# A change to a kernel

A Trainium2 kernel in Tile for eight cores. Each change is traced through the code before it is run; then its result is given, and at the end why.

## The inputs

From the reference program:

~~~python
kernel_name = 'mk_xattn_ffn_d1_seqx_r4_634ee4'
~~~

The reference program's inputs, by name, type and shape, before any split over the cores:

~~~text
x: bfloat16 [16, 128, 1024]
ctx_4096: bfloat16 [16, 128, 1024]
L0_xattn_Wq_d: bfloat16 [1024, 128]
L0_xattn_W_qk: bfloat16 [128, 1024]
L0_xattn_Wkv_d: bfloat16 [1024, 64]
L0_xattn_Wv_u: bfloat16 [64, 1024]
L0_ffn_route_w: bfloat16 [8, 1024]
L0_ffn_A: bfloat16 [8, 16, 1024]
L0_ffn_Bw: bfloat16 [8, 1024, 16]
~~~

## The kernel

This version passes the check below.

~~~python
import concourse.tile as tile
from concourse import mybir, bass, masks
from concourse.libnrt import (
    PhysicalAddress,
    TRN2_NUM_CORES_PER_NODE as NODE,
    get_dma_mask_from_physical,
    logical_to_physical_core_id,
)
BF = mybir.dt.bfloat16
F32 = mybir.dt.float32
F32R = mybir.dt.float32r
U32 = mybir.dt.uint32
AF = mybir.ActivationFunctionType
ALU = mybir.AluOpType
AX = mybir.AxisListType
ENG = mybir.EngineType
ALL = ("core_a", "core_b", "hbm")
E = 1024
EPS = 1e-5
MU, NW = 136, 266
SCHEDULE = """
ident G
tx1A P 0
st0A V
tx0A P 1
st1A V
agA V
tc1A P 2
srmA G
bmA P 3
tc0A P 4
cs P 5
veA V
ex1A S
ex0A V
pwA G
wd G
ec1A S
ncs V
ec0A V
brA P 6
bmsA S
st1B S
cqA P 7
tA V
ckA P 0
cqTA V
st0B S
q0A P 1
q1A P 2
ckTA V
tx0B P 3
ssaB G
eq0A V
tx1B P 5
eq1A S
ex0B V
ex1B V
vA P 4 7
ssbB G
s0A P 6 0
ev1A S
pt P 1
ev0A S
z0A P 3 2
m00A V
m01A V
mnB P 5
tc0B P 7
srmB V
n00A P
veB V
s1A P 6 4
wm S
tc1B P 1
pwB G
bmB P 0
ec0B S
n01A P
cqB P 5
x00A S
m10A V
brB P 7
z1A P 3 6
m11A V
bmsB S
tB V
n10A P
a00A P 0
x01A S
cqTB V
ec1B S
r00A V
pb G
x10A S
a01A P 2
r01A V
u00A V
u01A V
n11A P
q0B P 4
wall N
a10A P 5
x11A S
eq0B S
ckB P 1
ckTB S
r10A V
a11A P 7
q1B P 3
y01A V
u10A V
y00A G
r11A V
s0B P 0 6
y10A G
eq1B S
ws P 2
yt0A P 4
u11A V
m01B V
s1B P 1 5
m00B V
w0A S
m10B V
y11A G
z0B P 7 3
ey0A S
yt1A P 6
w1A S
n00B P
sscA G
ey1A V
x00B S
h0A P 0
vB P 4 1
h1A P
ews S
m11B V
ev0B S
lgA V
n01B P
ssdA G
vfA V
x01B S
mxA V
z1B P 6 7
n10B P
rvA V
a00B P 2
miA V
rs0A P 5
rs1A P 4
gmA V
gA V
r00B V
whA V
x10B S
a01B P 0
wtA P 3
u00B V
r01B V
ev1B S
n11B P
ewtA V
a10B P 6
y00B V
u01B V
x11B S
r10B V
f1A P
f0A P
a11B P 2
o1A V
r11B V
y01B V
yt0B P 1
u11B V
o0A S
u10B V
y11B V
w0B S
ey0B S
y10B V
w1B S
yt1B P 3
sscB G
ey1B V
h0B P 0
ssdB G
h1B P
lgB V
rs1B P 7
rs0B P 4
vfB V
mxB V
rvB V
miB V
gmB V
gB V
whB V
wtB P 5
ewtB V
f0B P
o0B V
f1B P
o1B S
"""
def input_shard_spec():
    return {
        "x": (ALL, None, None),
        "ctx_4096": (ALL, None, None),
        "L0_ffn_route_w": (None, ALL),
        "L0_ffn_A": (None, None, ALL),
        "L0_ffn_Bw": (None, ALL, None),
    }
def phys(lg, parity):
    return logical_to_physical_core_id(lg, parity, trn_type="TRN2")
def flat(ap):
    return ap.rearrange("p a b -> p (a b)")
def kernel(tc, ins, outs):
    nc = tc.nc
    out = outs[0]
    x, ctx = ins["x"], ins["ctx_4096"]
    V, S, G, T = nc.vector, nc.scalar, nc.gpsimd, nc.tensor
    def copy(eng, dst, src):
        if eng == "S":
            S.copy(dst, src)
        else:
            {"V": V, "G": G}[eng].tensor_copy(dst, src)
    with tc.sbuf_pool(name="sb", bufs=1) as sb, tc.psum_pool(name="ps", bufs=1) as pp:
        def tl(name, shape, dt=F32):
            return sb.tile(list(shape), dt, name=name)
        xs = [tl(f"x{b}", [128, 1024], BF) for b in range(2)]
        cs = [tl(f"c{b}", [128, 1024], BF) for b in range(2)]
        wq = tl("wq", [128, 8, 128], BF)
        wkv = tl("wkv", [128, 8, 64], BF)
        wqk = tl("wqk", [128, 1024], BF)
        wv = tl("wv", [128, 512], BF)
        a_in = tl("a_in", [128, 128], BF)
        r_in = tl("r_in", [8, 128], BF)
        b_in = tl("b_in", [128, 8, 16], BF)
        wq_src = ins["L0_xattn_Wq_d"].rearrange("(h p c) l -> p h c l", h=2, c=4)
        wkv_src = ins["L0_xattn_Wkv_d"].rearrange("(h p c) l -> p h c l", h=2, c=4)
        ld = nc.sync.dma_start
        for h in range(2):
            ld(out=xs[0][:, 512 * h : 512 * h + 512], in_=x[0, :, 512 * h : 512 * h + 512])
        for h in range(2):
            ld(out=cs[0][:, 512 * h : 512 * h + 512], in_=ctx[0, :, 512 * h : 512 * h + 512])
        ld(out=wq[:].rearrange("p (h c) l -> p h (c l)", h=2), in_=wq_src.rearrange("p h c l -> p h (c l)"))
        ld(out=wkv[:].rearrange("p (h c) l -> p h (c l)", h=2), in_=wkv_src.rearrange("p h c l -> p h (c l)"))
        ld(out=wqk[:], in_=ins["L0_xattn_W_qk"][:, :])
        ld(out=xs[1][:], in_=x[1])
        ld(out=wv[0:64, :], in_=ins["L0_xattn_Wv_u"][:, 0:512])
        ld(out=wv[64:128, :], in_=ins["L0_xattn_Wv_u"][:, 512:1024])
        ld(out=r_in[:], in_=ins["L0_ffn_route_w"][:, :])
        ld(out=a_in[:], in_=ins["L0_ffn_A"].rearrange("e r d -> (e r) d"))
        ld(out=b_in[:], in_=ins["L0_ffn_Bw"].rearrange("e o r -> o e r"))
        ld(out=cs[1][:], in_=ctx[1])
        ident = tl("ident", [128, 128], BF)
        identr = tl("identr", [128, 128], F32R)
        ones = tl("ones", [128, 512], BF)
        pm = tl("pm", [128, 2], BF)
        half = tl("half", [128, 1])
        iota8 = tl("iota8", [128, 8], U32)
        warm = tl("warm", [128, 1])
        wkv2 = tl("wkv2", [128, 8, 2, 64], BF)
        ncs = tl("ncs", [128, 1])
        wmine = tl("wmine", [128, NW], BF)
        wall = tl("wall", [128, 8, NW], BF)
        wsm = tl("wsm", [128, 136])
        vt = [tl(f"vt{b}", [128, 16, 65], BF) for b in range(2)]
        recv = [[tl(f"recv{b}{h}", [128, 8, 512], BF) for h in range(2)] for b in range(2)]
        outt = [[tl(f"outt{b}{h}", [128, 512], BF) for h in range(2)] for b in range(2)]
        coll = tc.collective(
            replica_groups=[list(range(8))],
            shared_outs=[wall[:], *[recv[b][h][:] for b in range(2) for h in range(2)]],
            sems=5,
        )
        with coll as cc:
            class Stages:
                def __init__(s, b):
                    s.b = b
                    s.n = 0
                    t = lambda name, shape, dt=F32: tl(f"{name}{b}", shape, dt)
                    s.xT, s.cT, s.qT, s.yT = (t(n, [128, 8, 128], BF) for n in ("xT", "cT", "qT", "yT"))
                    s.stats, s.mv = t("stats", [128, 12]), t("mv", [128, 2])
                    s.sq, s.ss, s.ve, s.rs = t("sq", [128, 2]), t("ss", [128, 2]), t("ve", [128, 1]), t("rs", [128, 1], F32R)
                    s.mean = t("mean", [128, 1], F32R)
                    s.mb, s.t1 = t("mb", [128, 128]), t("tt", [128, 128])
                    s.cqT, s.ckT = t("cqT", [128, 128], BF), t("ckT", [128, 128], BF)
                    s.y1 = t("y1", [128, 1024], BF)
                    s.sq2, s.ss2, s.ve2, s.rv = t("sqb", [128, 2]), t("ssb", [128, 2]), t("veb", [128, 1]), t("rv", [128, 1])
                    s.t2, s.m8, s.i8, s.g = t("t2", [128, 136]), t("m8", [128, 8]), t("i8", [128, 8], U32), t("g", [128, 8])
                    s.gm, s.wh, s.whT = t("gm", [128, 1]), t("wh", [128, 8, 16], BF), t("whT", [128, 128], BF)
                    s.nm = {k: t("nm" + k, [128, 4], BF) for k in ("00", "01", "10", "11")}
                    s.ex = {k: t("ex" + k, [128, 4, 128], BF) for k in s.nm}
                    s.rc = {k: t("rc" + k, [128, 4, 1]) for k in s.nm}
                    s.un = {k: t("un" + k, [128, 4, 64], BF) for k in s.nm}
                    s.p = {}
                def bank(s, key, k, shape=(128, 512), dt=F32):
                    s.p[key] = pp.tile(list(shape), dt, name=f"p{key}_{s.b}", tag=f"bank{k}")
                    return s.p[key]
                def do_ident(s, e, bk):
                    pass
                do_wall = do_ident
                def do_cs(s, e, bk):
                    p = s.bank("cs", bk[0])
                    for c in range(8):
                        T.matmul(p[:, 0:1], lhsT=wq[:, c, :], rhs=ones[:, 0:1], start=c == 0, stop=c == 7)
                def do_ncs(s, e, bk):
                    V.tensor_scalar(out=ncs[:], in0=s.p["cs"][:, 0:1], scalar1=-1.0, scalar2=None, op0=ALU.mult)
                def do_wd(s, e, bk):
                    G.tensor_copy(wkv2[:], wkv[:].unsqueeze(2).to_broadcast([128, 8, 2, 64]))
                def do_pt(s, e, bk):
                    p = s.bank("pt", bk[0], (128, 264), BF)
                    T.transpose(p[:, 0:8], r_in[:], ident[0:8, 0:8])
                    T.transpose(p[:, 8:136], a_in[:], ident[:])
                    T.transpose(p[:, 136:264], flat(b_in[:]), ident[:])
                def do_wm(s, e, bk):
                    copy(e, wmine[:, 0:136], s.p["pt"][:, 0:136])
                    copy(e, wmine[:, 138:NW], s.p["pt"][:, 136:264])
                def do_pb(s, e, bk):
                    inc = cc.remote_dma_broadcast_einops(wall[:], wmine[:], remote_sem=cc.sems[4], repeat="R p f -> S p R f")
                    cc.wait_inc(cc.sems[4], inc, acquire=[wall[:]])
                def do_ws(s, e, bk):
                    p = s.bank("ws", bk[0])
                    for c in range(8):
                        T.matmul(p[:, 0:136], lhsT=ones[:, 0:128], rhs=wall[:, c, 0:136], start=c == 0, stop=c == 7)
                def do_ews(s, e, bk):
                    copy(e, wsm[:], s.p["ws"][:, 0:136])
                def trans(s, key, src, h, bk):
                    p = s.bank(key, bk[0], (128, 512), BF)
                    for c in range(4):
                        T.transpose(p[:, c * 128 : (c + 1) * 128], src[:, 512 * h + c : 512 * h + 512 : 4], ident[:])
                def do_tx(s, e, bk, h):
                    s.trans(f"tx{h}", xs[s.b], h, bk)
                def do_ex(s, e, bk, h):
                    copy(e, flat(s.xT[:, 4 * h : 4 * h + 4, :]), s.p[f"tx{h}"][:])
                def do_tc(s, e, bk, h):
                    s.trans(f"tc{h}", cs[s.b], h, bk)
                def do_ec(s, e, bk, h):
                    copy(e, flat(s.cT[:, 4 * h : 4 * h + 4, :]), s.p[f"tc{h}"][:])
                def do_st(s, e, bk, h):
                    src = xs[s.b][:, 512 * h : 512 * h + 512]
                    if e == "V":
                        V.bn_stats(out=s.stats[:, 6 * h : 6 * h + 6], in_=src)
                    else:
                        junk = tl(f"junk{s.b}{h}", [128, 512], BF)
                        S.activation(junk[:], src, AF.Square, accum_out=s.sq[:, h : h + 1])
                def do_ag(s, e, bk):
                    V.bn_aggr(out=s.mv[:], in_=s.stats[:])
                def sums(s, ss, sq, stage):
                    if stage == 0:
                        G.tensor_tensor(out=ss[:, 0:1], in0=sq[:, 0:1], in1=sq[:, 1:2], op=ALU.add)
                    else:
                        G.tensor_scalar(out=ss[:, 1:2], in0=ss[:, 0:1], scalar1=1.0 / E, scalar2=EPS, op0=ALU.mult, op1=ALU.add)
                def do_ssa(s, e, bk):
                    s.sums(s.ss, s.sq, 0)
                def do_ssb(s, e, bk):
                    s.sums(s.ss, s.sq, 1)
                def do_mn(s, e, bk):
                    p = s.bank("mn", bk[0])
                    for c in range(8):
                        T.matmul(p[:, 0:2], lhsT=s.xT[:, c, :], rhs=pm[:], start=c == 0, stop=c == 7)
                def do_srm(s, e, bk):
                    copy(e, s.mean[:], s.mv[:, 0:1] if s.b == 0 else s.p["mn"][:, 0:1])
                def var(s, dst, ss, p):
                    V.scalar_tensor_tensor(out=dst[:], in0=p[:, 1:2], scalar=p[:, 0:1], in1=ss[:, 1:2], op0=ALU.mult, op1=ALU.add)
                def do_ve(s, e, bk):
                    if s.b == 0:
                        V.tensor_scalar(out=s.ve[:], in0=s.mv[:, 1:2], scalar1=EPS, scalar2=None, op0=ALU.add)
                    else:
                        s.var(s.ve, s.ss, s.p["mn"])
                def do_pw(s, e, bk):
                    G.tensor_tensor(out=s.rs[:], in0=s.ve[:], in1=half[:], op=ALU.pow)
                def spread(s, key, col, bk):
                    p = s.bank(key, bk[0])
                    T.matmul(p[:, 0:128], lhsT=col[:].to_broadcast([128, 128]), rhs=identr[:], start=True, stop=True)
                def do_bm(s, e, bk):
                    s.spread("bm", s.mean, bk)
                def do_bms(s, e, bk):
                    copy(e, s.mb[:], s.p["bm"][:, 0:128])
                def do_br(s, e, bk):
                    s.spread("br", s.rs, bk)
                def do_cq(s, e, bk):
                    p = s.bank("cq", bk[0])
                    for c in range(8):
                        T.matmul(p[:, 0:128], lhsT=wq[:, c, :], rhs=s.xT[:, c, :], start=c == 0, stop=c == 7)
                def do_t(s, e, bk):
                    V.scalar_tensor_tensor(out=s.t1[:], in0=s.mb[:], scalar=ncs[:], in1=s.p["cq"][:, 0:128], op0=ALU.mult, op1=ALU.add)
                def do_cqT(s, e, bk):
                    V.tensor_tensor(out=s.cqT[:], in0=s.t1[:], in1=s.p["br"][:, 0:128], op=ALU.mult)
                def do_q(s, e, bk, h):
                    p = s.bank(f"q{h}", bk[0])
                    for i in range(4):
                        j = 128 * (4 * h + i)
                        T.matmul(p[:, i * 128 : i * 128 + 128], lhsT=wqk[:, j : j + 128], rhs=s.cqT[:], start=True, stop=True)
                def do_eq(s, e, bk, h):
                    copy(e, flat(s.qT[:, 4 * h : 4 * h + 4, :]), s.p[f"q{h}"][:])
                def do_ck(s, e, bk):
                    p = s.bank("ck", bk[0])
                    for c in range(8):
                        T.matmul(p[:, 0:128], lhsT=wkv2[:, c, :, :].rearrange("p t l -> p (t l)"), rhs=s.cT[:, c, :], start=c == 0, stop=c == 7)
                def do_ckT(s, e, bk):
                    copy(e, s.ckT[:], s.p["ck"][:, 0:128])
                def do_v(s, e, bk):
                    for h in range(2):
                        sl = slice(64 * h, 64 * h + 64)
                        T.matmul(s.bank(f"v{h}", bk[h])[:], lhsT=s.ckT[sl, :], rhs=wv[sl, :], start=True, stop=True)
                def do_ev(s, e, bk, h):
                    copy(e, vt[s.b][:, 8 * h : 8 * h + 8, 0:64], s.p[f"v{h}"][:].rearrange("p (h d) -> p h d", d=64))
                def do_s(s, e, bk, h):
                    ps = [s.bank(f"s{h}{p}", bk[p]) for p in range(2)]
                    for i in range(4):
                        for p in range(2):
                            sl = slice(64 * p, 64 * p + 64)
                            T.matmul(ps[p][:, i * 128 : i * 128 + 128], lhsT=s.qT[sl, 4 * h + i, :], rhs=s.ckT[sl, :], start=True, stop=True)
                def do_z(s, e, bk, h):
                    for p in range(2):
                        sl = slice(64 * p, 64 * p + 64)
                        T.matmul(s.bank(f"z{h}{p}", bk[p])[:], lhsT=s.ckT[sl, :], rhs=flat(s.qT[sl, 4 * h : 4 * h + 4, :]), start=True, stop=False)
                def do_m(s, e, bk, h, p):
                    k = f"{h}{p}"
                    V.tensor_reduce(out=s.nm[k][:], in_=s.p["s" + k][:].rearrange("p (h k) -> p h k", k=128), axis=AX.X, op=ALU.max, negate=True)
                def do_n(s, e, bk, h, p):
                    k = f"{h}{p}"
                    for i in range(4):
                        T.matmul(
                            s.p["z" + k][:, i * 128 : i * 128 + 128],
                            lhsT=s.nm[k][:, i : i + 1].to_broadcast([128, 128]),
                            rhs=ident[:],
                            start=False,
                            stop=i == 3,
                        )
                def do_x(s, e, bk, h, p):
                    k = f"{h}{p}"
                    S.activation(flat(s.ex[k][:]), s.p["z" + k][:], AF.Exp, scale=0.125)
                def do_a(s, e, bk, h, p):
                    k = f"{h}{p}"
                    u = s.bank("u" + k, bk[0], (128, 4, 65))
                    for i in range(4):
                        T.matmul(u[:, i, :], lhsT=s.ex[k][:, i, :], rhs=vt[s.b][:, 2 * (4 * h + i) + p, :], start=True, stop=True)
                def do_r(s, e, bk, h, p):
                    k = f"{h}{p}"
                    V.reciprocal(s.rc[k][:], s.p["u" + k][:, :, 64:65])
                def do_u(s, e, bk, h, p):
                    k = f"{h}{p}"
                    V.tensor_tensor(out=s.un[k][:], in0=s.p["u" + k][:, :, 0:64], in1=s.rc[k][:].to_broadcast([128, 4, 64]), op=ALU.mult)
                def do_y(s, e, bk, h, p):
                    y1v, xv = (a[:].rearrange("p (a t d) -> p a t d", t=2, d=64)[:, 4 * h : 4 * h + 4, p, :] for a in (s.y1, xs[s.b]))
                    {"V": V, "G": G}[e].tensor_tensor(out=y1v, in0=s.un[f"{h}{p}"][:], in1=xv, op=ALU.add)
                def do_w(s, e, bk, h):
                    junk = tl(f"junky{s.b}{h}", [128, 512], BF)
                    S.activation(junk[:], s.y1[:, 512 * h : 512 * h + 512], AF.Square, accum_out=s.sq2[:, h : h + 1])
                def do_ssc(s, e, bk):
                    s.sums(s.ss2, s.sq2, 0)
                def do_ssd(s, e, bk):
                    s.sums(s.ss2, s.sq2, 1)
                def do_yt(s, e, bk, h):
                    p = s.bank(f"yt{h}", bk[0], (128, 512), BF)
                    for c in range(4):
                        o = 512 * h + 128 * c
                        T.transpose(p[:, c * 128 : (c + 1) * 128], s.y1[:, o : o + 128], ident[:])
                def do_ey(s, e, bk, h):
                    copy(e, flat(s.yT[:, 4 * h : 4 * h + 4, :]), s.p[f"yt{h}"][:])
                def do_h(s, e, bk, h):
                    if h == 0:
                        s.bank("h", bk[0])
                    for c in range(4 * h, 4 * h + 4):
                        T.matmul(s.p["h"][:, 0:138], lhsT=s.yT[:, c, :], rhs=wall[:, c, 0:138], start=c == 0, stop=c == 7)
                def do_vf(s, e, bk):
                    s.var(s.ve2, s.ss2, s.p["h"][:, MU : MU + 2])
                def do_rv(s, e, bk):
                    V.reciprocal(s.rv[:], s.ve2[:])
                def do_lg(s, e, bk):
                    p = s.p["h"]
                    V.scalar_tensor_tensor(out=s.t2[:], in0=wsm[:], scalar=p[:, MU + 1 : MU + 2], in1=p[:, 0:136], op0=ALU.mult, op1=ALU.add)
                def do_mx(s, e, bk):
                    V.max(out=s.m8[:], in_=s.t2[:, 0:8])
                def do_mi(s, e, bk):
                    V.max_index(out=s.i8[:], in_max=s.m8[:], in_values=s.t2[:, 0:8])
                def do_gm(s, e, bk):
                    V.tensor_tensor(out=s.gm[:], in0=s.m8[:, 0:1], in1=s.rv[:], op=ALU.mult)
                def do_g(s, e, bk):
                    V.tensor_tensor(out=s.g[:], in0=iota8[:], in1=s.i8[:, 0:1].to_broadcast([128, 8]), op=ALU.is_equal)
                def do_wh(s, e, bk):
                    V.scalar_tensor_tensor(
                        out=s.wh[:],
                        in0=s.t2[:, 8:136].rearrange("p (e r) -> p e r", r=16),
                        scalar=s.gm[:],
                        in1=s.g[:].unsqueeze(2).to_broadcast([128, 8, 16]),
                        op0=ALU.mult,
                        op1=ALU.mult,
                    )
                def do_wt(s, e, bk):
                    T.transpose(s.bank("wt", bk[0], (128, 128), BF)[:], flat(s.wh[:]), ident[:])
                def do_ewt(s, e, bk):
                    copy(e, s.whT[:], s.p["wt"][:])
                def do_rs(s, e, bk, h):
                    T.matmul(s.bank(f"o{h}", bk[0])[:], lhsT=ident[:], rhs=s.y1[:, 512 * h : 512 * h + 512], start=True, stop=False)
                def do_f(s, e, bk, h):
                    T.matmul(s.p[f"o{h}"][:], lhsT=s.whT[:], rhs=wall[:, 4 * h : 4 * h + 4, 138:NW], start=False, stop=True)
                def do_o(s, e, bk, h):
                    copy(e, outt[s.b][h][:], s.p[f"o{h}"][:])
                def do_dm(s, e, bk, n, key="dm"):
                    p = s.bank(f"{key}{s.n}", bk[0])
                    s.n += 1
                    for _ in range(n):
                        T.matmul(p[:], lhsT=ones[:, 0:128], rhs=ones[:], start=True, stop=True)
            A, B = Stages(0), Stages(1)
            masks.make_identity(nc, ident[:])
            V.memset(ones[:], 1.0)
            V.memset(pm[:, 0:1], 1.0 / E)
            V.memset(pm[:, 1:2], -1.0 / E)
            V.memset(half[:], -0.5)
            S.activation(warm[:], half[:], AF.Exp)
            for k in range(8):
                V.memset(iota8[:, k : k + 1], k)
            V.tensor_copy(identr[:], ident[:])
            for b in range(2):
                G.memset(vt[b][:, :, 64:65], 1.0)
            G.memset(wmine[:, MU : MU + 1], 1.0 / E)
            G.memset(wmine[:, MU + 1 : MU + 2], -1.0 / E)
            with tc.manual_schedule(engines={ENG.PE, ENG.DVE, ENG.Activation, ENG.Pool}):
                A.do_dm("P", [7], 5)
                for line in SCHEDULE.split("\n"):
                    w = line.split()
                    if not w:
                        continue
                    name, stage = w[0], A
                    if name[-1] in "AB":
                        name, stage = name[:-1], B if name[-1] == "B" else A
                    digits = [int(ch) for ch in name if ch.isdigit()]
                    getattr(stage, "do_" + name.rstrip("0123456789"))(w[1], [int(k) for k in w[2:]], *digits)
            ov = out.rearrange("(r b) q f -> q r b f", b=2)
            for arm in tc.SwitchCoreId([ENG.Pool, ENG.SP], n=2 * NODE):
                par = arm.node_id_4 & 1
                rank = arm.logical % 8
                lg0 = arm.logical - rank
                root = phys(lg0, par)
                if rank == 0:
                    cc.wait_entry_barrier(synchronizes=[])
                    total = sum(bin(get_dma_mask_from_physical(phys(lg0 + r, par), root)).count("1") for r in range(1, 8))
                    for b in range(2):
                        for h in range(2):
                            fs = slice(512 * h, 512 * h + 512)
                            nc.sync.dma_start(out=ov[:, 0, b, fs], in_=outt[b][h][:])
                        for h in range(2):
                            fs = slice(512 * h, 512 * h + 512)
                            cc.wait_inc(cc.sems[2 * b + h], total, acquire=[recv[b][h][:]])
                            nc.sync.dma_start(out=ov[:, 1:8, b, fs], in_=recv[b][h][:, 1:8, :])
                else:
                    mask = get_dma_mask_from_physical(arm.pa.phys % NODE, root)
                    pa = PhysicalAddress.from_phys(root)
                    for b in range(2):
                        for h in range(2):
                            cc.remote_dma(
                                recv[b][h][:, rank, :],
                                outt[b][h][:],
                                remote_sem=cc.sems[2 * b + h],
                                pid=pa.pnc,
                                routing_id=arm.pa.rid,
                                dma_engine_mask=mask,
                            )
~~~

## The check

Each version is built for the chip and then run in the instruction-level simulator with its race detector on. The run must end, and the outputs must be finite and agree with the reference within bounds. A version can fail by a data race, a semaphore race, a deadlock, NaN or inf, wrong values, a read of memory that it has not written, or a refusal by the build. The simulator fills memory that was never written with NaN and refuses most reads of bytes that still belong to an earlier tile. Tile gives a tile its slot at its first write; tiles of one tag take their slots in the order in which the code first writes them, while other ready work may be reordered; a deadlock over slots is found when the kernel is built.

## Change 1, to the kernel above

~~~diff
--- before.py
+++ after.py
@@ -17,194 +17,194 @@
 ALL = ("core_a", "core_b", "hbm")
 E = 1024
 EPS = 1e-5
-MU, NW = 136, 266
+NW = 264
+MU, NC = 136, 138
 SCHEDULE = """
+st0A V
 ident G
-tx1A P 0
-st0A V
-tx0A P 1
 st1A V
+tx0A P 0
+tc0A P 1
+tx1A P 2
 agA V
-tc1A P 2
 srmA G
-bmA P 3
-tc0A P 4
-cs P 5
 veA V
 ex1A S
+pwA G
+ec0A V
+wd G
+cs P 3
 ex0A V
-pwA G
-wd G
+tc1A P 4
 ec1A S
+bmA P 5
+cqA P 6
+bmsA V
 ncs V
-ec0A V
-brA P 6
-bmsA S
+pt P 7
+brA P 1
+ckA P 0
+ckTA S
+tA V
+cqTA V
+q0A P 2
+q1A P 5
+wm V
+vA P 3 4
+eq0A S
+tx1B P 6
+s0A P 1 7
+eq1A V
+s1A P 0 2
+ex1B V
 st1B S
-cqA P 7
-tA V
-ckA P 0
-cqTA V
+m01A V
+ev0A S
+ev1A S
+tx0B P 5
+m00A V
+m10A V
+z0A P 6 3
+m11A V
+pb G
+ex0B S
+n01A P
+z1A P 7 4
 st0B S
-q0A P 1
-q1A P 2
-ckTA V
-tx0B P 3
-ssaB G
-eq0A V
-tx1B P 5
-eq1A S
-ex0B V
-ex1B V
-vA P 4 7
-ssbB G
-s0A P 6 0
-ev1A S
-pt P 1
-ev0A S
-z0A P 3 2
-m00A V
-m01A V
+n00A P
+x01A S
+tc0B P 1
 mnB P 5
-tc0B P 7
+n10A P
+ssbB V
+a01A P 0
+x00A S
 srmB V
-n00A P
 veB V
-s1A P 6 4
-wm S
-tc1B P 1
+tc1B P 3
 pwB G
-bmB P 0
-ec0B S
-n01A P
+r01A V
+bmB P 2
+ec0B V
+u01A V
+x10A S
 cqB P 5
-x00A S
-m10A V
+a00A P 6
+bmsB S
 brB P 7
-z1A P 3 6
-m11A V
-bmsB S
 tB V
-n10A P
-a00A P 0
-x01A S
+r00A V
+ec1B S
 cqTB V
-ec1B S
-r00A V
-pb G
-x10A S
-a01A P 2
-r01A V
+n11A P
+y01A G
+a10A P 1
+r10A V
 u00A V
-u01A V
-n11A P
-q0B P 4
 wall N
-a10A P 5
+y00A G
+ckB P 2
+u10A V
 x11A S
+q0B P 0
+a11A P 3
+r11A V
+ckTB S
+ws P 5
+u11A V
+ews V
 eq0B S
-ckB P 1
-ckTB S
-r10A V
-a11A P 7
-q1B P 3
-y01A V
-u10A V
-y00A G
-r11A V
-s0B P 0 6
-y10A G
+w0A S
+q1B P 7
+s0B P 4 6
+y10A V
+yt0A P 2
+y11A V
+m01B V
 eq1B S
-ws P 2
-yt0A P 4
-u11A V
-m01B V
-s1B P 1 5
+w1A S
+wc0 G
+ey0A S
+z0B P 1 0
+yt1A P 3
 m00B V
-w0A S
+s1B P 5 7
+wc1 G
+n01B P
+ey1A S
+vB P 6 4
+x01B S
+h0A P 2
+sscA V
+h1A P
+n00B P
 m10B V
-y11A G
-z0B P 7 3
-ey0A S
-yt1A P 6
-w1A S
-n00B P
-sscA G
-ey1A V
+m11B V
+rs1A P 3
+ev0B S
+a01B P 5
+mxA V
 x00B S
-h0A P 0
-vB P 4 1
-h1A P
-ews S
-m11B V
-ev0B S
-lgA V
-n01B P
-ssdA G
+z1B P 0 7
 vfA V
-x01B S
-mxA V
-z1B P 6 7
+miA V
+rvA V
+gA V
 n10B P
-rvA V
-a00B P 2
-miA V
-rs0A P 5
-rs1A P 4
 gmA V
-gA V
+a00B P 6
+ev1B S
+x10B S
+r01B V
+whA V
+wtA P 1
+u01B V
+n11B P
 r00B V
-whA V
-x10B S
-a01B P 0
-wtA P 3
+ewtA V
 u00B V
-r01B V
-ev1B S
-n11B P
-ewtA V
-a10B P 6
+y01B V
+f0A P 2
+x11B S
+f1A P
+a11B P 4
 y00B V
-u01B V
-x11B S
+o01A V
+o00A V
+yt0B P 5
+o10A S
+r11B V
+o11A S
+ey0B S
+a10B P 1
 r10B V
-f1A P
-f0A P
-a11B P 2
-o1A V
-r11B V
-y01B V
-yt0B P 1
 u11B V
-o0A S
 u10B V
 y11B V
 w0B S
-ey0B S
 y10B V
+yt1B P 0
+h0B P 6
+rs1B P 7
+ey1B V
 w1B S
-yt1B P 3
-sscB G
-ey1B V
-h0B P 0
-ssdB G
 h1B P
-lgB V
-rs1B P 7
-rs0B P 4
+sscB V
+mxB V
 vfB V
-mxB V
+miB V
 rvB V
-miB V
+gB V
 gmB V
-gB V
 whB V
-wtB P 5
+wtB P 3
 ewtB V
-f0B P
-o0B V
+f0B P 2
 f1B P
-o1B S
+o11B S
+o01B V
+o10B S
+o00B V
 """
 def input_shard_spec():
     return {
@@ -249,13 +249,13 @@
             ld(out=cs[0][:, 512 * h : 512 * h + 512], in_=ctx[0, :, 512 * h : 512 * h + 512])
         ld(out=wq[:].rearrange("p (h c) l -> p h (c l)", h=2), in_=wq_src.rearrange("p h c l -> p h (c l)"))
         ld(out=wkv[:].rearrange("p (h c) l -> p h (c l)", h=2), in_=wkv_src.rearrange("p h c l -> p h (c l)"))
-        ld(out=wqk[:], in_=ins["L0_xattn_W_qk"][:, :])
-        ld(out=xs[1][:], in_=x[1])
-        ld(out=wv[0:64, :], in_=ins["L0_xattn_Wv_u"][:, 0:512])
-        ld(out=wv[64:128, :], in_=ins["L0_xattn_Wv_u"][:, 512:1024])
         ld(out=r_in[:], in_=ins["L0_ffn_route_w"][:, :])
         ld(out=a_in[:], in_=ins["L0_ffn_A"].rearrange("e r d -> (e r) d"))
         ld(out=b_in[:], in_=ins["L0_ffn_Bw"].rearrange("e o r -> o e r"))
+        ld(out=wqk[:], in_=ins["L0_xattn_W_qk"][:, :])
+        ld(out=wv[0:64, :], in_=ins["L0_xattn_Wv_u"][:, 0:512])
+        ld(out=wv[64:128, :], in_=ins["L0_xattn_Wv_u"][:, 512:1024])
+        ld(out=xs[1][:], in_=x[1])
         ld(out=cs[1][:], in_=ctx[1])
         ident = tl("ident", [128, 128], BF)
         identr = tl("identr", [128, 128], F32R)
@@ -268,14 +268,16 @@
         ncs = tl("ncs", [128, 1])
         wmine = tl("wmine", [128, NW], BF)
         wall = tl("wall", [128, 8, NW], BF)
-        wsm = tl("wsm", [128, 136])
+        wcen = tl("wcen", [128, 8, NC], BF)
+        invE = tl("invE", [128, 128], BF)
+        wsm = tl("wsm", [128, MU])
         vt = [tl(f"vt{b}", [128, 16, 65], BF) for b in range(2)]
-        recv = [[tl(f"recv{b}{h}", [128, 8, 512], BF) for h in range(2)] for b in range(2)]
-        outt = [[tl(f"outt{b}{h}", [128, 512], BF) for h in range(2)] for b in range(2)]
+        recv = [[tl(f"recv{b}{h}", [128, 8, 256], BF) for h in range(4)] for b in range(2)]
+        outt = [[tl(f"outt{b}{h}", [128, 256], BF) for h in range(4)] for b in range(2)]
         coll = tc.collective(
             replica_groups=[list(range(8))],
-            shared_outs=[wall[:], *[recv[b][h][:] for b in range(2) for h in range(2)]],
-            sems=5,
+            shared_outs=[wall[:], *[recv[b][h][:] for b in range(2) for h in range(4)]],
+            sems=9,
         )
         with coll as cc:
             class Stages:
@@ -285,13 +287,13 @@
                     t = lambda name, shape, dt=F32: tl(f"{name}{b}", shape, dt)
                     s.xT, s.cT, s.qT, s.yT = (t(n, [128, 8, 128], BF) for n in ("xT", "cT", "qT", "yT"))
                     s.stats, s.mv = t("stats", [128, 12]), t("mv", [128, 2])
-                    s.sq, s.ss, s.ve, s.rs = t("sq", [128, 2]), t("ss", [128, 2]), t("ve", [128, 1]), t("rs", [128, 1], F32R)
+                    s.sq, s.ss, s.ve, s.rs = t("sq", [128, 2]), t("ss", [128, 1]), t("ve", [128, 1]), t("rs", [128, 1], F32R)
                     s.mean = t("mean", [128, 1], F32R)
                     s.mb, s.t1 = t("mb", [128, 128]), t("tt", [128, 128])
                     s.cqT, s.ckT = t("cqT", [128, 128], BF), t("ckT", [128, 128], BF)
                     s.y1 = t("y1", [128, 1024], BF)
-                    s.sq2, s.ss2, s.ve2, s.rv = t("sqb", [128, 2]), t("ssb", [128, 2]), t("veb", [128, 1]), t("rv", [128, 1])
-                    s.t2, s.m8, s.i8, s.g = t("t2", [128, 136]), t("m8", [128, 8]), t("i8", [128, 8], U32), t("g", [128, 8])
+                    s.sq2, s.ss2, s.ve2, s.rv = t("sqb", [128, 2]), t("ssb", [128, 1]), t("veb", [128, 1]), t("rv", [128, 1])
+                    s.m8, s.i8, s.g = t("m8", [128, 8]), t("i8", [128, 8], U32), t("g", [128, 8])
                     s.gm, s.wh, s.whT = t("gm", [128, 1]), t("wh", [128, 8, 16], BF), t("whT", [128, 128], BF)
                     s.nm = {k: t("nm" + k, [128, 4], BF) for k in ("00", "01", "10", "11")}
                     s.ex = {k: t("ex" + k, [128, 4, 128], BF) for k in s.nm}
@@ -318,17 +320,19 @@
                     T.transpose(p[:, 8:136], a_in[:], ident[:])
                     T.transpose(p[:, 136:264], flat(b_in[:]), ident[:])
                 def do_wm(s, e, bk):
-                    copy(e, wmine[:, 0:136], s.p["pt"][:, 0:136])
-                    copy(e, wmine[:, 138:NW], s.p["pt"][:, 136:264])
+                    copy(e, wmine[:], s.p["pt"][:])
                 def do_pb(s, e, bk):
-                    inc = cc.remote_dma_broadcast_einops(wall[:], wmine[:], remote_sem=cc.sems[4], repeat="R p f -> S p R f")
-                    cc.wait_inc(cc.sems[4], inc, acquire=[wall[:]])
+                    inc = cc.remote_dma_broadcast_einops(wall[:], wmine[:], remote_sem=cc.sems[8], repeat="R p f -> S p R f")
+                    cc.wait_inc(cc.sems[8], inc, acquire=[wall[:]])
                 def do_ws(s, e, bk):
                     p = s.bank("ws", bk[0])
                     for c in range(8):
-                        T.matmul(p[:, 0:136], lhsT=ones[:, 0:128], rhs=wall[:, c, 0:136], start=c == 0, stop=c == 7)
+                        T.matmul(p[:, 0:136], lhsT=invE[:], rhs=wall[:, c, 0:136], start=c == 0, stop=c == 7)
                 def do_ews(s, e, bk):
                     copy(e, wsm[:], s.p["ws"][:, 0:136])
+                def do_wc(s, e, bk, h):
+                    cs_ = slice(4 * h, 4 * h + 4)
+                    G.tensor_tensor(out=wcen[:, cs_, 0:MU], in0=wall[:, cs_, 0:MU], in1=wsm[:].unsqueeze(1).to_broadcast([128, 4, MU]), op=ALU.subtract)
                 def trans(s, key, src, h, bk):
                     p = s.bank(key, bk[0], (128, 512), BF)
                     for c in range(4):
@@ -347,18 +351,13 @@
                         V.bn_stats(out=s.stats[:, 6 * h : 6 * h + 6], in_=src)
                     else:
                         junk = tl(f"junk{s.b}{h}", [128, 512], BF)
-                        S.activation(junk[:], src, AF.Square, accum_out=s.sq[:, h : h + 1])
+                        S.activation(junk[:], src, AF.Square, scale=1.0 / 32, accum_out=s.sq[:, h : h + 1])
                 def do_ag(s, e, bk):
                     V.bn_aggr(out=s.mv[:], in_=s.stats[:])
-                def sums(s, ss, sq, stage):
-                    if stage == 0:
-                        G.tensor_tensor(out=ss[:, 0:1], in0=sq[:, 0:1], in1=sq[:, 1:2], op=ALU.add)
-                    else:
-                        G.tensor_scalar(out=ss[:, 1:2], in0=ss[:, 0:1], scalar1=1.0 / E, scalar2=EPS, op0=ALU.mult, op1=ALU.add)
-                def do_ssa(s, e, bk):
-                    s.sums(s.ss, s.sq, 0)
+                def sums(s, ss, sq):
+                    V.scalar_tensor_tensor(out=ss[:], in0=sq[:, 0:1], scalar=EPS, in1=sq[:, 1:2], op0=ALU.add, op1=ALU.add)
                 def do_ssb(s, e, bk):
-                    s.sums(s.ss, s.sq, 1)
+                    s.sums(s.ss, s.sq)
                 def do_mn(s, e, bk):
                     p = s.bank("mn", bk[0])
                     for c in range(8):
@@ -366,7 +365,7 @@
                 def do_srm(s, e, bk):
                     copy(e, s.mean[:], s.mv[:, 0:1] if s.b == 0 else s.p["mn"][:, 0:1])
                 def var(s, dst, ss, p):
-                    V.scalar_tensor_tensor(out=dst[:], in0=p[:, 1:2], scalar=p[:, 0:1], in1=ss[:, 1:2], op0=ALU.mult, op1=ALU.add)
+                    V.scalar_tensor_tensor(out=dst[:], in0=p[:, 1:2], scalar=p[:, 0:1], in1=ss[:], op0=ALU.mult, op1=ALU.add)
                 def do_ve(s, e, bk):
                     if s.b == 0:
                         V.tensor_scalar(out=s.ve[:], in0=s.mv[:, 1:2], scalar1=EPS, scalar2=None, op0=ALU.add)
@@ -452,11 +451,9 @@
                     {"V": V, "G": G}[e].tensor_tensor(out=y1v, in0=s.un[f"{h}{p}"][:], in1=xv, op=ALU.add)
                 def do_w(s, e, bk, h):
                     junk = tl(f"junky{s.b}{h}", [128, 512], BF)
-                    S.activation(junk[:], s.y1[:, 512 * h : 512 * h + 512], AF.Square, accum_out=s.sq2[:, h : h + 1])
+                    S.activation(junk[:], s.y1[:, 512 * h : 512 * h + 512], AF.Square, scale=1.0 / 32, accum_out=s.sq2[:, h : h + 1])
                 def do_ssc(s, e, bk):
-                    s.sums(s.ss2, s.sq2, 0)
-                def do_ssd(s, e, bk):
-                    s.sums(s.ss2, s.sq2, 1)
+                    s.sums(s.ss2, s.sq2)
                 def do_yt(s, e, bk, h):
                     p = s.bank(f"yt{h}", bk[0], (128, 512), BF)
                     for c in range(4):
@@ -468,18 +465,15 @@
                     if h == 0:
                         s.bank("h", bk[0])
                     for c in range(4 * h, 4 * h + 4):
-                        T.matmul(s.p["h"][:, 0:138], lhsT=s.yT[:, c, :], rhs=wall[:, c, 0:138], start=c == 0, stop=c == 7)
+                        T.matmul(s.p["h"][:, 0:NC], lhsT=s.yT[:, c, :], rhs=wcen[:, c, :], start=c == 0, stop=c == 7)
                 def do_vf(s, e, bk):
                     s.var(s.ve2, s.ss2, s.p["h"][:, MU : MU + 2])
                 def do_rv(s, e, bk):
                     V.reciprocal(s.rv[:], s.ve2[:])
-                def do_lg(s, e, bk):
-                    p = s.p["h"]
-                    V.scalar_tensor_tensor(out=s.t2[:], in0=wsm[:], scalar=p[:, MU + 1 : MU + 2], in1=p[:, 0:136], op0=ALU.mult, op1=ALU.add)
                 def do_mx(s, e, bk):
-                    V.max(out=s.m8[:], in_=s.t2[:, 0:8])
+                    V.max(out=s.m8[:], in_=s.p["h"][:, 0:8])
                 def do_mi(s, e, bk):
-                    V.max_index(out=s.i8[:], in_max=s.m8[:], in_values=s.t2[:, 0:8])
+                    V.max_index(out=s.i8[:], in_max=s.m8[:], in_values=s.p["h"][:, 0:8])
                 def do_gm(s, e, bk):
                     V.tensor_tensor(out=s.gm[:], in0=s.m8[:, 0:1], in1=s.rv[:], op=ALU.mult)
                 def do_g(s, e, bk):
@@ -487,7 +481,7 @@
                 def do_wh(s, e, bk):
                     V.scalar_tensor_tensor(
                         out=s.wh[:],
-                        in0=s.t2[:, 8:136].rearrange("p (e r) -> p e r", r=16),
+                        in0=s.p["h"][:, 8:136].rearrange("p (e r) -> p e r", r=16),
                         scalar=s.gm[:],
                         in1=s.g[:].unsqueeze(2).to_broadcast([128, 8, 16]),
                         op0=ALU.mult,
@@ -500,14 +494,20 @@
                 def do_rs(s, e, bk, h):
                     T.matmul(s.bank(f"o{h}", bk[0])[:], lhsT=ident[:], rhs=s.y1[:, 512 * h : 512 * h + 512], start=True, stop=False)
                 def do_f(s, e, bk, h):
-                    T.matmul(s.p[f"o{h}"][:], lhsT=s.whT[:], rhs=wall[:, 4 * h : 4 * h + 4, 138:NW], start=False, stop=True)
-                def do_o(s, e, bk, h):
-                    copy(e, outt[s.b][h][:], s.p[f"o{h}"][:])
-                def do_dm(s, e, bk, n, key="dm"):
-                    p = s.bank(f"{key}{s.n}", bk[0])
+                    if h == 0:
+                        s.bank("o0", bk[0])
+                    T.matmul(s.p[f"o{h}"][:], lhsT=s.whT[:], rhs=wall[:, 4 * h : 4 * h + 4, 136:NW], start=h == 0, stop=True)
+                def do_o(s, e, bk, h, k):
+                    dst, src = outt[s.b][2 * h + k][:], s.p[f"o{h}"][:, 256 * k : 256 * k + 256]
+                    if h == 0:
+                        V.tensor_tensor(out=dst, in0=src, in1=s.y1[:, 256 * k : 256 * k + 256], op=ALU.add)
+                    else:
+                        S.copy(dst, src)
+                def do_dm(s, e, bk, cols):
+                    p = s.bank(f"dm{s.n}", bk[0])
                     s.n += 1
-                    for _ in range(n):
-                        T.matmul(p[:], lhsT=ones[:, 0:128], rhs=ones[:], start=True, stop=True)
+                    for n in cols:
+                        T.matmul(p[:, 0:n], lhsT=ones[:, 0:128], rhs=ones[:, 0:n], start=True, stop=True)
             A, B = Stages(0), Stages(1)
             masks.make_identity(nc, ident[:])
             V.memset(ones[:], 1.0)
@@ -520,10 +520,11 @@
             V.tensor_copy(identr[:], ident[:])
             for b in range(2):
                 G.memset(vt[b][:, :, 64:65], 1.0)
-            G.memset(wmine[:, MU : MU + 1], 1.0 / E)
-            G.memset(wmine[:, MU + 1 : MU + 2], -1.0 / E)
+            G.memset(wcen[:, :, MU : MU + 1], 1.0 / E)
+            G.memset(wcen[:, :, MU + 1 : MU + 2], -1.0 / E)
+            G.memset(invE[:], 1.0 / E)
             with tc.manual_schedule(engines={ENG.PE, ENG.DVE, ENG.Activation, ENG.Pool}):
-                A.do_dm("P", [7], 5)
+                A.do_dm("P", [7], [512, 512, 512, 256])
                 for line in SCHEDULE.split("\n"):
                     w = line.split()
                     if not w:
@@ -543,22 +544,22 @@
                     cc.wait_entry_barrier(synchronizes=[])
                     total = sum(bin(get_dma_mask_from_physical(phys(lg0 + r, par), root)).count("1") for r in range(1, 8))
                     for b in range(2):
-                        for h in range(2):
-                            fs = slice(512 * h, 512 * h + 512)
+                        for h in (2, 0, 3, 1):
+                            fs = slice(256 * h, 256 * h + 256)
                             nc.sync.dma_start(out=ov[:, 0, b, fs], in_=outt[b][h][:])
-                        for h in range(2):
-                            fs = slice(512 * h, 512 * h + 512)
-                            cc.wait_inc(cc.sems[2 * b + h], total, acquire=[recv[b][h][:]])
+                        for h in (2, 0, 3, 1):
+                            fs = slice(256 * h, 256 * h + 256)
+                            cc.wait_inc(cc.sems[4 * b + h], total, acquire=[recv[b][h][:]])
                             nc.sync.dma_start(out=ov[:, 1:8, b, fs], in_=recv[b][h][:, 1:8, :])
                 else:
                     mask = get_dma_mask_from_physical(arm.pa.phys % NODE, root)
                     pa = PhysicalAddress.from_phys(root)
                     for b in range(2):
-                        for h in range(2):
+                        for h in (2, 0, 3, 1):
                             cc.remote_dma(
                                 recv[b][h][:, rank, :],
                                 outt[b][h][:],
-                                remote_sem=cc.sems[2 * b + h],
+                                remote_sem=cc.sems[4 * b + h],
                                 pid=pa.pnc,
                                 routing_id=arm.pa.rid,
                                 dma_engine_mask=mask,
~~~

### Trace

1. Hunks in order.
- Constants: NW 266→264, MU=136, new NC=138.
- SCHEDULE: new order and banks. Removed: ssa, ssd, lg, rs0. Added: wc0, wc1, four o stages per batch, banks on f0.
- Loads: r_in, a_in, b_in move ahead of wqk and wv.
- Tiles: new wcen [128,8,138], invE; recv and outt become four 256-column pieces; sems 5→9.
- Stage tiles: ss and ss2 become [128,1]; t2 is dropped.
- wm is one copy; pb uses sems[8]; ws uses invE; new do_wc on GpSimd.
- Square gains scale=1/32; sums is one Vector op; var reads ss[:].
- h uses wcen; mx, mi and wh read PSUM h.
- f0 opens its own bank; do_o is split by k; dm takes a column list.
- Memsets move to wcen and invE.
- Gather loops run over h in (2,0,3,1) with sems[4b+h].

2. Centering arithmetic. ws gives p[m,n] = (1/E)·Σ W[e,n] over 8×128 rows, the column mean on every partition. `wcen = wall − wsm` gives y·(W − colmean) = y·W − mean(y)·ΣW. The old lg computed y·W + (−mean)·wsm with wsm = ΣW, so the two are equal. 1/1024 is exact in bf16. wcen adds one bf16 rounding, of the size the weights already carry.

3. Writers of wcen. Columns 0:136 come from wc0 (chunks 0-3) and wc1 (chunks 4-7). Columns 136 and 137 come from the memsets over all 8 chunks. In the schedule: wm, pb, ws, ews, wc0, wc1, then h0A and h1A. All wc operands are in SBUF, which GpSimd may touch. Every byte h reads has a writer ahead of it.

4. Layout of wmine. pt is (128,264) bf16, 528 B, written at 0:8, 8:136, 136:264. `copy(e, wmine[:], s.p["pt"][:])` matches 264 columns. Bw now sits at 136:264, and f reads `136:NW`, 128 columns × 4 chunks = 512 output columns, one bank.

5. Variance. Square((x/32)) sums to Σx²/1024. sums gives (sq0+EPS)+sq1 = E[x²]+EPS. var gives (−mean)·mean + ss. Orders: st1B, st0B before ssbB, then mnB before veB. w0A, w1A precede sscA, which precedes vfA. w0B, w1B precede sscB, which precedes vfB. The values match the old two-step form.

6. Do producers precede consumers in the new trace order?
- cqA follows ex1A and ex0A; ckA follows ec0A, ec1A, wd; tA follows bmsA, ncs, cqA.
- s0A and z0A follow eq0A; s1A and z1A follow eq1A.
- a01A, a00A follow ev0A and ev1A.
- For B, a01B comes after ev0B but before ev1B. It reads vt slots 2·(0+i)+1 = 1,3,5,7, inside ev0's 0:8. a00B reads 0,2,4,6. a11B and a10B read slots 8-15 and follow ev1B.
- yt0A follows y01A, y00A; yt1A follows y10A, y11A; rs1A follows both halves of columns 512:1024.
- w0B follows y00B, y01B; yt1B and rs1B follow y11B, y10B.
- h0B is issued before ey1B but uses only chunks 0-3, which ey0B wrote. h1B follows ey1B.
No read of an unwritten tile appears.

7. Bank reuse: each new tile must come after the last reader of the previous one, or the fixed per-engine order could close a cycle.
- Bank 0: tx0A/ex0A, ckA/ckTA, s10A/m10A, a01A/u01A, q0B/eq0B, z01B/x01B, z10B/x10B, yt1B/ey1B.
- Bank 1: tc0A/ec0A, brA/cqTA, s00A/m00A, tc0B/ec0B, a10A/u10A, z00B/x00B, wtA/ewtA, a10B.
- Bank 2: tx1A/ex1A, q0A/eq0A, s11A/m11A, bmB/bmsB, ckB/ckTB, yt0A/ey0A, hA/whA, o0A/o00A, o0B.
- Bank 3: cs/ncs, v0A/ev0A, z01A/x01A, tc1B/ec1B, a11A/u11A, yt1A/ey1A, o1A/o11A, wtB.
- Bank 4: tc1A/ec1A, v1A/ev1A, z11A/x11A, s00B/m00B, v1B/ev1B, a11B.
- Bank 5: bmA/bmsA, q1A/eq1A, tx0B/ex0B, mnB/veB, cqB/tB, ws/ews, s10B/m10B, a01B/u01B, yt0B.
- Bank 6: cqA/tA, tx1B/ex1B, z00A/x00A, a00A/u00A, s01B/m01B, v0B/ev0B, a00B/u00B, hB.
- Bank 7: dm, pt/wm, s01A/m01A, z10A/x10A, brB/cqTB, q1B/eq1B, s11B/m11B, z11B/x11B, o1B.
In each chain the reader's line stands above the next writer's line, so the single trace order is a valid execution and the slots close no cycle.

8. Row tiles. s, z and v put the 0:64 and 64:128 halves into different banks in every line: 1/7, 0/2, 6/3, 7/4, 3/4, 4/6, 5/7, 1/0, 0/7, 6/4. The Trainium skill's PSUM page warns against two row tiles in one bank; none is paired so.

9. Accumulation flags. f0 has start=True on a fresh bank 2 and overwrites 512 columns. f1 has start=False onto o1, opened by rs1 with start=True on bank 3 (A) or 7 (B), and no other matmul enters that bank between them. h0A opens bank 2 at c=0 and h1A continues; v, n and s lines in between write other banks. The bits hold.

10. Output stages. "o01A" gives digits [0,1]. For h=0, o0[:,256k:] + y1[:,256k:] covers y1 columns 0:512, with one PSUM input. For h=1, the residual came through rs1. outt index 2h+k maps to fs = 256·(2h+k), matching output columns. All four pieces are written for both batches. Bank 2 is read by Vector only and banks 3 and 7 by Scalar only, so the two engines never share a bank here.

11. PSUM operands on Vector. max reads h[:,0:8] as its one input. max_index has in_max in SBUF and in_values in PSUM. wh has in0 in PSUM, gm as an SBUF pointer scalar, and g in SBUF. vf has in0 and the pointer scalar in PSUM with ss in SBUF. The Trainium skill's PSUM page allows one PSUM tensor input, does not count pointer scalars, and exempts the match-load pair behind max_index. All start at partition 0, and fp32 reads are aligned.

12. Semaphores. sems 0-7 serve recv[b][h] at 4b+h, 8 serves the broadcast, and sems=9 covers them. Each of ranks 1-7 sends one remote_dma per semaphore, and rank 0 waits for `total`, the sum of mask bits over those seven senders. One transfer set per semaphore means no other increment can meet the wait. The senders' rows are 512 B at recv[:, rank, :], disjoint per rank. pb runs on GpSimd ahead of pwB, y01A and wc; of the stages it needs only wm, which no later GpSimd work feeds, so the broadcast wait likely resolves on all cores.

13. Space. recv and outt totals are unchanged; wcen adds 2208 B and invE 256 B. The dm widths 512 and 256 fit `ones` and one bank.

14. Weighing. No fault is certain. The riskiest new accesses are the Vector max and max_index reads from PSUM h, closed by the one-PSUM-input rule of step 11, and h's read of wcen, closed by wc0/wc1 and the memsets standing before h0A. A routing flip from the extra rounding of wcen, or a builder limit on nine semaphores, remains possible but is not shown by the code. The forecast is a pass.

Verdict before the run: it passes the check (chance of passing: 80 in 100).

### Result

The version passed the check.

## Why change 1 passed

A near version deadlocked:

~~~text
concourse.bass_interp.DeadlockException: Deadlock detected!
Tile mean1_212 (needed by I-439, InstTensorCopy from kernel.py::230) is waiting for a slot of tag 'mean1' (without tag= or offset=, a tile's tag is its name) of pool 'sb' (bufs=1); all of that tag's slots are held by mean1_137.
If the tiles on a line above must be live at the same time, raise bufs= for their tag or give some of them another tag.
Core 0, ins I-445, InstTensorScalarPtr from kernel.py::368 deadlocked waiting for instruction I-439, InstTensorCopy from kernel.py::230 to start in instruction I-445
[cut]
~~~

From that version to this one (the hunks that bear on the fault; one other is left out):

~~~diff
--- before.py
+++ after.py
@@ -22,173 +22,173 @@
 SCHEDULE = """
 st0A V
+ident G
 st1A V
+tx0A P 0
+tc0A P 1
+tx1A P 2
 agA V
-ident G
-tx0A P 0
 srmA G
-tx1A P 1
-ex1A V
 veA V
-tc1A P 2
+ex1A S
 pwA G
-ec1A V
-bmA P 3
-tc0A P 4
-ex0A S
+ec0A V
 wd G
-cs P 5
+cs P 3
+ex0A V
+tc1A P 4
+ec1A S
+bmA P 5
 cqA P 6
-ec0A S
-pt P 7
-brA P 0
-ckA P 1
 bmsA V
 ncs V
+pt P 7
+brA P 1
+ckA P 0
+ckTA S
 tA V
 cqTA V
-q1A P 2
-ckTA S
-q0A P 3
-eq0A V
-vA P 5 4
-eq1A S
+q0A P 2
+q1A P 5
+wm V
+vA P 3 4
+eq0A S
+tx1B P 6
+s0A P 1 7
+eq1A V
+s1A P 0 2
+ex1B V
+st1B S
+m01A V
+ev0A S
+ev1A S
+tx0B P 5
+m00A V
+m10A V
+z0A P 6 3
+m11A V
+pb G
+ex0B S
+n01A P
+z1A P 7 4
 st0B S
-tx0B P 6
-wm V
-ex0B V
-tx1B P 0
-ex1B V
-ev0A S
-s0A P 1 2
-ev1A S
-z0A P 3 7
-st1B S
-tc1B P 6
-s1A P 5 0
+n00A P
+x01A S
+tc0B P 1
+mnB P 5
+n10A P
+ssbB V
+a01A P 0
+x00A S
+srmB V
+veB V
+tc1B P 3
+pwB G
+r01A V
+bmB P 2
+ec0B V
+u01A V
+x10A S
+cqB P 5
+a00A P 6
+bmsB S
+brB P 7
+tB V
+r00A V
 ec1B S
-m00A V
-tc0B P 4
-n00A P
-m01A V
-x00A S
-ssbB V
-pb G
-m11A V
-mnB P 1
-n01A P
-srmB V
-x01A S
-z1A P 2 6
-veB V
-pwB G
-a00A P 0
-m10A V
-bmB P 3
+cqTB V
 n11A P
-r00A V
-cqB P 1
-bmsB S
+y01A G
+a10A P 1
+r10A V
+u00A V
+wall N
+y00A G
+ckB P 2
+u10A V
 x11A S
-a01A P 7
-wall N
-ec0B V
-n10A P
-u00A V
-brB P 5
-x10A S
+q0B P 0
 a11A P 3
-ckB P 4
-y00A G
-tB V
-r01A V
-cqTB V
 r11A V
-u01A V
 ckTB S
-q0B P 6
+ws P 5
 u11A V
-a10A P 0
-ws P 1
-r10A V
-u10A V
-y01A G
 ews V
 eq0B S
-s0B P 5 2
+w0A S
+q1B P 7
+s0B P 4 6
 y10A V
-q1B P 7
-w0A S
-yt0A P 4
+yt0A P 2
+y11A V
+m01B V
+eq1B S
+w1A S
+wc0 G
+ey0A S
+z0B P 1 0
+yt1A P 3
 m00B V
-y11A G
-wc0 G
-eq1B S
-ey0A S
-z0B P 3 6
-m01B V
-yt1A P 0
+s1B P 5 7
 wc1 G
-s1B P 1 5
-w1A S
+n01B P
+ey1A S
+vB P 6 4
+x01B S
+h0A P 2
+sscA V
+h1A P
 n00B P
+m10B V
+m11B V
+rs1A P 3
+ev0B S
+a01B P 5
+mxA V
 x00B S
-vB P 7 2
-h0A P 4
-ey1A V
-h1A P
-ev0B S
-n01B P
-m11B V
-m10B V
-z1B P 0 5
-sscA V
-a00B P 3
-mxA V
+z1B P 0 7
 vfA V
 miA V
 rvA V
+gA V
+n10B P
+gmA V
+a00B P 6
+ev1B S
+x10B S
+r01B V
+whA V
+wtA P 1
+u01B V
 n11B P
-gA V
-ev1B S
-gmA V
-rs1A P 1
 r00B V
-whA V
+ewtA V
 u00B V
-x01B S
-a01B P 7
-wtA P 2
-r01B V
-ewtA V
+y01B V
+f0A P 2
+x11B S
+f1A P
+a11B P 4
 y00B V
-n10B P
-u01B V
-x11B S
-a11B P 6
+o01A V
+o00A V
+yt0B P 5
+o10A S
 r11B V
-f0A P 4
-x10B S
-o01A V
-f1A P
-o00A V
-o10A S
-a10B P 3
+o11A S
+ey0B S
+a10B P 1
 r10B V
 u11B V
-y01B V
 u10B V
-yt0B P 5
-o11A S
+y11B V
 w0B S
-y11B V
 y10B V
+yt1B P 0
+h0B P 6
+rs1B P 7
+ey1B V
 w1B S
-ey0B V
-yt1B P 2
-ey1B V
-h0B P 7
+h1B P
 sscB V
-rs1B P 0
-h1B P
 mxB V
 vfB V
@@ -270,5 +270,5 @@
         wall = tl("wall", [128, 8, NW], BF)
         wcen = tl("wcen", [128, 8, NC], BF)
-        mean1 = tl("mean1", [128, 128], BF)
+        invE = tl("invE", [128, 128], BF)
         wsm = tl("wsm", [128, MU])
         vt = [tl(f"vt{b}", [128, 16, 65], BF) for b in range(2)]
@@ -328,5 +328,5 @@
                     p = s.bank("ws", bk[0])
                     for c in range(8):
-                        T.matmul(p[:, 0:136], lhsT=mean1[:], rhs=wall[:, c, 0:136], start=c == 0, stop=c == 7)
+                        T.matmul(p[:, 0:136], lhsT=invE[:], rhs=wall[:, c, 0:136], start=c == 0, stop=c == 7)
                 def do_ews(s, e, bk):
                     copy(e, wsm[:], s.p["ws"][:, 0:136])
@@ -523,5 +523,5 @@
             G.memset(wcen[:, :, MU : MU + 1], 1.0 / E)
             G.memset(wcen[:, :, MU + 1 : MU + 2], -1.0 / E)
-            G.memset(mean1[:], 1.0 / E)
+            G.memset(invE[:], 1.0 / E)
             with tc.manual_schedule(engines={ENG.PE, ENG.DVE, ENG.Activation, ENG.Pool}):
                 A.do_dm("P", [7], [512, 512, 512, 256])
~~~

The easiest place to break was the name of the new constant tile. The message states the rule: without `tag=` or `offset=`, a tile's tag is its name, and pool `sb` has `bufs=1`, so equal names share one slot.

The near version wrote `tl("mean1", [128, 128], BF)`. The helper `tl(f"{name}{b}", ...)` turns `t("mean", [128, 1], F32R)` of `Stages(1)` into `mean1` as well. The constant, likely `mean1_137`, takes the slot at `G.memset(mean1[:], 1.0 / E)` and holds it until `ws` has read it. B's mean, likely `mean1_212`, needs that slot at `srmB` (I-439, the tensor copy). I-445, likely `veB`, stands behind that copy on Vector.

`bmB` reads B's mean and precedes `ws` in the manual PE order. So `ws` waits behind `bmB`, `bmB` waits for `srmB`, and `srmB` waits for `ws` to free the slot.

This version also has `srmB` and `bmB` ahead of `ws`, so the new order is not what protects it (the old name under this schedule: not run). The protecting line is `invE = tl("invE", [128, 128], BF)`, a name no other tile produces. `wcen`, `recv{b}{h}` and `outt{b}{h}` are also unique. The pass is a simulator result; the chip was not run.

The trace in hindsight. Steps 3, 6 and 7 carried the forecast: writers stand before readers, and the eight bank chains recount correctly. No step compared `invE` or `wcen` with the generated tile names, which is the risk the near version shows; step 7's "the slots close no cycle" tested PSUM bank tags only.

Step 9 is false in "v, n and s lines in between": only `sscA V` stands between `h0A` and `h1A`. Between `h0B` and `h1B` the one matmul is `rs1B` on bank 7, not bank 6, so the conclusion holds.

The result settles step 14's doubts: nine semaphores build, and the rounding of `wcen` stays within bounds on these inputs.

To carry over. When a change adds an untagged tile to a `bufs=1` pool, expand every generated name such as `f"{name}{b}"` and compare it with the new name. If two names match, check that the first tile's last reader does not stand behind a consumer of the second tile in a fixed engine order.
